# A change to a kernel

A Trainium2 kernel in Tile for eight cores. Each change is traced through the code before it is run; then its result is given, and at the end why.

## The inputs

From the reference program:

~~~python
kernel_name = 'mk_conv_seq_d2_conv_nchw64_5712fa'
~~~

The reference program's inputs, by name, type and shape, before any split over the cores:

~~~text
x: bfloat16 [8, 64, 256, 256]
L0_conv_gn_w: bfloat16 [64]
L0_conv_gn_b: bfloat16 [64]
L0_conv_gate_w: bfloat16 [64, 64]
L0_conv_gate_b: bfloat16 [64]
L0_conv_upd_w: bfloat16 [64, 64]
L0_conv_upd_b: bfloat16 [64]
L1_conv_norm1_w: bfloat16 [64]
L1_conv_norm1_b: bfloat16 [64]
L1_conv_fgn1_w: bfloat16 [64, 2, 3, 3]
L1_conv_fgn1_b: bfloat16 [64]
L1_conv_fgn2_w: bfloat16 [1152, 64, 1, 1]
L1_conv_fgn2_b: bfloat16 [1152]
L1_conv_norm2_w: bfloat16 [64]
L1_conv_norm2_b: bfloat16 [64]
L1_conv_ffn1_w: bfloat16 [128, 64, 1, 1]
L1_conv_ffn1_b: bfloat16 [128]
L1_conv_ffn2_w: bfloat16 [64, 128, 1, 1]
L1_conv_ffn2_b: bfloat16 [64]
~~~

## The kernel

This version passes the check below. Parts that the changes do not touch are left out, as marked.

~~~python
import numpy as np
import ml_dtypes
import concourse.bass as bass
from concourse import mybir
from concourse.replica_groups import get_dma_mask_from_physical, logical_to_physical_core_id
from concourse.libnrt import PhysicalAddress
F32 = mybir.dt.float32
F16 = mybir.dt.float16
BF = mybir.dt.bfloat16
ACT = mybir.ActivationFunctionType
ALU = mybir.AluOpType
AX = mybir.AxisListType
PI = float(np.pi)
# ... lines 14 to 16 left out
def _consts():
# ... lines 18 to 36 left out
    dim = -al * S[kw] / 16.0
    dim[127] = np.where(w % 2 == 0, 1.0, -1.0) / 16.0
# ... lines 39 to 43 left out
    half = p // 64
# ... lines 45 to 53 left out
    hm = (hrow[:, None] == half[None, :]).astype(np.float32)
# ... lines 55 to 68 left out
def kernel(tc, ins, outs):
    nc = tc.nc
    out = outs[0]
    x = ins["x"]
    pid = nc.partition_id()
    K = _consts()
    dram = {k: nc.inline_tensor(np.ascontiguousarray(v), name="cst_" + k) for k, v in K.items()}
    V, A, P, T, D = nc.vector, nc.scalar, nc.gpsimd, nc.tensor, nc.sync
    x1d = nc.dram_tensor("x1d", [2, 64, 256, 128], F16)
    def flat(t, n):
        return t[:].rearrange("p a b -> p (a b)") if n == 3 else t[:]
    cp = tc.alloc_tile_pool(name="const", bufs=1)
    cp.__enter__() if hasattr(cp, "__enter__") else None
    def const(name, dt, shape=None):
        a = K[name]
        t = cp.tile(list(a.shape), dt, name="c_" + name)
        P.dma_start(t[:], dram[name][:])
        return t
    gnp = tc.alloc_tile_pool(name="gn0", bufs=1, side="right")
# ... lines 88 to 118 stand in the diff
    fb2 = cp.tile([128, 2, 9], F32, name="fb2")
    w1t = cp.tile([128, 128], BF, name="w1t")
# ... lines 121 to 189 stand in the diff
        junk = s1.tile([128, 4096], BF, name="junk")
        nd = na = 0
        for i in range(8):
            if i in ACT_CHUNKS:
                A.activation(junk[:], xg[i][:], ACT.Square, accum_out=acc[:, 1, na:na + 1])
                A.activation(junk[:], xg[i][:], ACT.Copy, accum_out=acc[:, 0, na:na + 1])
                na += 1
            else:
                for q in range(8):
                    V.bn_stats(st[:, nd * 8 + q, :], xg[i][:, q * 512:(q + 1) * 512])
                nd += 1
        mv = s1.tile([128, 2], F32, name="mv")
        V.bn_aggr(mv[:], st[:].rearrange("p a b -> p (a b)"))
        m2 = s1.tile([128, 2], F32, name="m2")
        V.tensor_tensor(m2[:, 1:2], mv[:, 0:1], mv[:, 0:1], op=ALU.mult)
        V.tensor_tensor(m2[:, 1:2], m2[:, 1:2], mv[:, 1:2], op=ALU.add)
        V.tensor_copy(m2[:, 0:1], mv[:, 0:1])
        asum = s1.tile([128, 2], F32, name="asum")
# ... lines 208 to 214 stand in the diff
        V.tensor_tensor(gs[:, 2:3], gs[:, 0:1], gs[:, 0:1], op=ALU.mult)
        V.tensor_tensor(gs[:, 2:3], gs[:, 1:2], gs[:, 2:3], op=ALU.subtract)
        A.activation(gs[:, 3:4], gs[:, 2:3], ACT.Sqrt, bias=epsc[:, 0:1])
        V.reciprocal(gs[:, 3:4], gs[:, 3:4])
        V.tensor_tensor(gs[:, 4:5], gs[:, 3:4], gnw[:], op=ALU.mult)
        V.tensor_tensor(gs[:, 5:6], gs[:, 4:5], gs[:, 0:1], op=ALU.mult)
# ... lines 221 to 232 stand in the diff
            for hh in range(2):
# ... lines 234 to 240 stand in the diff
    vp = tc.alloc_tile_pool(name="v2p", bufs=1, side="left")
    v2 = vp.tile([128, 256, 128], F16, name="v2")
    ap_ = tc.alloc_tile_pool(name="a2p", bufs=1, side="left")
# ... lines 244 to 251 stand in the diff
            X[i] = sp3.tile([128, R * 256], BF, name="xt2")
            rows_in(X[i][:], i * R, R, A)
        load_x(0)
        load_x(1)
        def v4(t):
            return t[:].rearrange("p r (a w) -> p r a w", a=2)
        def pm(t):
            return t[:].rearrange("p a r w -> p r a w")
        def gates(i):
            xt = X.pop(i)
            g = sp3.tile([128, R, 256], F16, name="g")
            u = sp3.tile([128, R, 256], F16, name="u")
            om = sp3.tile([128, 2, R, 128], F16, name="om")
            S[i] = (g, u, om)
            for q in range(R // 4):
                pg = pp.tile([128, 4, 256], F32, name="pg")
# ... lines 268 to 277 left out
        def keep(i):
# ... lines 279 to 282 left out
            for hh in range(2):
                for wh in range(2):
                    hs = hh * 128 + i * R
# ... lines 286 to 291 left out
        def out_(i):
# ... lines 293 to 295 left out
            for hh in range(2):
                for wh in range(2):
                    hs = hh * 128 + i * R
                    D.dma_start(v2[wh * 64:wh * 64 + 64, hs:hs + R, :], vv[hh * 64:hh * 64 + 64, wh, :, :])
        def back(i):
            for hh in range(2):
                hs = hh * 128 + i * R
                if hh == 0:
                    A.activation(a2[:, hs:hs + R, :], a2[:, hs:hs + R, :], ACT.Copy, scale=-1.0, bias=1.0)
                else:
                    V.tensor_scalar(a2[:, hs:hs + R, :], a2[:, hs:hs + R, :], -1.0, 1.0, op0=ALU.mult, op1=ALU.add)
        for st_ in range(16 + 5):
            if st_ + 2 < 16:
                load_x(st_ + 2)
            for fn, off in ((gates, 0), (scan, 2), (out_, 2), (keep, 0), (back, 5)):
                if 0 <= st_ - off < 16:
# ... lines 312 to 362 stand in the diff
        fw = y0p.tile([128, 2, 256], F16, name="fw")
        D.dma_start(fw[:], dram["fw"][:])
        xhp = tc.alloc_tile_pool(name="xhp", bufs=1, side="right")
        xh = xhp.tile([128, 2, 64, 256], F16, name="xh")
        HB = 8
        def norm1(i):
            ps = pp.tile([128, HB, 128], F32, name="ctr")
            for r in range(HB):
                T.matmul(ps[:, r, :], lhsT=v2[:, 2 * ((i % 16) * HB + r) + i // 16, :], rhs=cm[:], start=True, stop=True)
            eng, src = V, ps
            if i % 6 == 1:
                eng, src = P, sp.tile([128, HB, 128], F32, name="ctrs")
                A.activation(src[:], ps[:], ACT.Copy)
            for wh in range(2):
                eng.tensor_tensor(
# ... lines 378 to 384 stand in the diff
                for wh in range(2):
                    T.matmul(ps[:, c, :], lhsT=xh[:, wh, c0 + c, hm * 128:hm * 128 + 128], rhs=fw[:, wh, :],
                             start=(wh == 0), stop=(wh == 1))
            cs = slice(c0, c0 + 4)
            def yo(ri, j0, j1, half):
                return Yh[:, ri, j0:j1, half, cs].rearrange("p j c -> p c j")
            A.activation(yo(0, 0, 65, 0), ps[:, :, 0:65], ACT.Copy)
            A.activation(yo(0, 0, 65, 1), ps[:, :, 64:129], ACT.Copy)
            V.tensor_copy(yo(1, 0, 64, 1), ps[:, :, 192:256])
            if hm == 0 or c0 % 8 == 0:
                A.activation(yo(1, 1, 65, 0), ps[:, :, 129:193], ACT.Copy)
            else:
                V.tensor_copy(yo(1, 1, 65, 0), ps[:, :, 129:193])
        def ends(Yh):
            P.memset(Yh[:, 1, 0, 0, :], 0.0)
            P.memset(Yh[:, 1, 64, 1, :], 0.0)
        ends(Y[0])
        with tc.psum_pool(name="lnp", bufs=2) as pp:
            for i in range(16):
                norm1(i)
            for i in range(16):
                norm1(16 + i)
                wdft(0, 4 * i)
    vp.release()
# ... lines 409 to 416 stand in the diff
    zr = zp.tile([128, 65, 256], F16, name="zr")
    zi = zp.tile([128, 65, 256], F16, name="zi")
    zl = zp.tile([128, 65, 256], F16, name="zl")
    I16 = mybir.dt.int16
    order = tc.manual_schedule(engines={E.Activation})
    order.__enter__()
    with tc.sbuf_pool(name="d2s", bufs=1) as s1, tc.sbuf_pool(name="d2q", bufs=3) as sq_, tc.psum_pool(name="d2p", bufs=2) as pp:
        fh = s1.tile([128, 2, 2, 256], F16, name="fh")
        D.dma_start(fh[:], dram["fh"][:])
        oh = s1.tile([2, 512], F16, name="oh")
        D.dma_start(oh[:], dram["oh"][:])
        braw = s1.tile([1, 64], BF, name="braw")
        D.dma_start(braw[:], ins["L1_conv_norm1_b"][:].unsqueeze(0))
        bdc = s1.tile([1, 128], F16, name="bdc")
        V.memset(bdc[:], 0.0)
        V.tensor_scalar(bdc[:, 0:64], braw[:], 256.0, None, op0=ALU.mult)
        pend, pendl = [], []
        for j0 in range(0, 65, 4):
# ... lines 435 to 445 left out
            js = slice(j0, j0 + n)
            osb = sq_.tile([128, 4, 2, 128], F32, name="osb")
            sq = sq_.tile([128, 4, 2, 256], BF, name="zsq")
# ... lines 449 to 453 left out
            def energy(js=js, n=n, sq=sq, sm=sm):
                A.activation(sq[:, 0:n, 1, :], zi[:, js, :], ACT.Square)
                V.tensor_tensor(sq[:, 0:n, 0, :], zr[:, js, :], zr[:, js, :], op=ALU.mult)
                P.tensor_tensor(sm[:, 0:n], sq[:, 0:n, 0, :], sq[:, 0:n, 1, :], op=ALU.add)
            def logs(js=js, n=n, sm=sm):
                A.activation(zl[:, js, :], sm[:, 0:n], ACT.Ln, bias=epsc[:, 1:2])
# ... lines 460 to 464 left out
                pendl.pop(0)()
        for fn in pend + pendl:
            fn()
    y0p.release()
    mpp = tc.alloc_tile_pool(name="mpp", bufs=1, side="right")
    mp = [mpp.tile([128, 67, 258], BF, name="mp%d" % t) for t in range(2)]
    for t in range(2):
        P.memset(mp[t][:, :, 0:1], 0.0)
# ... lines 473 to 479 stand in the diff
            ab = sp.tile([128, 7, 256], F16, name="zab")
            A.activation(zl[:, js, :], zl[:, js, :], ACT.Exp, scale=0.5)
            P.tensor_copy(mp[0][:, 1 + j:1 + je, 1:257], zl[:, js, :])
            V.tensor_scalar(ab[:, 0:je - j].bitcast(I16), zr[:, js, :].bitcast(I16), 0x7FFF, None, op0=ALU.bitwise_and)
            V.tensor_tensor(ab[:, 0:je - j], zl[:, js, :], ab[:, 0:je - j], op=ALU.add)
            V.tensor_scalar(zl[:, js, :], ab[:, 0:je - j], 2e-5, None, op0=ALU.max)
        for j, je in CB:
            A.activation(zl[:, j:je, :], zl[:, j:je, :], ACT.Ln)
            V.tensor_scalar(zr[:, j:je, :].bitcast(I16), zr[:, j:je, :].bitcast(I16), -0x8000, None, op0=ALU.bitwise_and)
        for j, je in CB:
            js = slice(j, je)
            ab = sp.tile([128, 7, 256], F16, name="zab")
            A.activation(zl[:, js, :], zl[:, js, :], ACT.Exp, scale=-1.0)
            V.tensor_scalar(ab[:, 0:je - j].bitcast(I16), zi[:, js, :].bitcast(I16), 0x7FFF, None, op0=ALU.bitwise_and)
            V.tensor_tensor(zl[:, js, :], ab[:, 0:je - j], zl[:, js, :], op=ALU.mult)
            V.tensor_scalar(zi[:, js, :].bitcast(I16), zi[:, js, :].bitcast(I16), -0x8000, 0x3C00, op0=ALU.bitwise_and, op1=ALU.bitwise_or)
# ... lines 496 to 502 stand in the diff
                P.tensor_tensor(mp[1][:, 1 + j:1 + je, 1:257], zl[:, js, :], zi[:, js, :], op=ALU.mult)
            else:
                V.scalar_tensor_tensor(mp[1][:, 1 + j:1 + je, 1:257], zl[:, js, :], PI / 2, zi[:, js, :], op0=ALU.add, op1=ALU.mult)
        for t in range(2):
            D.dma_start(mp[t][0:64, 66, 1:257], mp[t][64:128, 2, 1:257])
            D.dma_start(mp[t][64:128, 0, 1:257], mp[t][0:64, 64, 1:257])
    order.__exit__(None, None, None)
    zp.release()
    y1p.release()
    hp = tc.alloc_tile_pool(name="hp", bufs=1, side="left")
    hT = hp.tile([128, 65, 256], BF, name="hT")
    dnp = tc.alloc_tile_pool(name="dnp", bufs=1, side="left")
    den0 = dnp.tile([128, 65, 256], BF, name="den0")
    den = [den0, hT]
    TAPS = [0, 1, 2, 3, 5, 6, 7, 8]
    dfc = tc.alloc_tile_pool(name="dfc", bufs=1, side="left")
    w2t = dfc.tile([128, 2, 18, 128], BF, name="w2t")
    D.dma_start(w2t[:], w2d[:])
# ... lines 521 to 554 stand in the diff
            for k in range(9):
                a, b = k // 3, k % 3
                for v in range(2 if n > 2 else 1):
                    m = min(2, n - 2 * v)
                    for t in range(2):
                        for hh in range(2):
                            cg = t * 64 + (hh ^ v) * 32
                            r = slice(hh * 64, hh * 64 + 64)
                            jj = j0 + 2 * v + b
                            T.matmul(ps[cg:cg + 32, 2 * v:2 * v + m, :], lhsT=cwt[r, t, k, hh * 32:hh * 32 + 32],
                                     rhs=mp[t][r, jj:jj + m, a:a + 256], start=(k == 0), stop=(k == 8))
            for v in range(2 if n > 2 else 1):
                m = min(2, n - 2 * v)
                j = j0 + 2 * v
                A.activation(hT[:, j:j + m, :], ps[:, 2 * v:2 * v + m, :], ACT.Gelu, bias=(fb1s if v else fb1)[:])
                if j == 0:
# ... lines 571 to 578 stand in the diff
            dl = s2.tile([128, 2, 9, 4], F32, name="dl")
            dmx = s2.tile([128, 2, 4], F32, name="dmx")
            de = s2.tile([128, 2, 4], F32, name="de")
            dp = s2.tile([128, 2, 9, 4], F32, name="dp")
            for tk in range(18):
                T.matmul(dps[:, tk // 9, tk % 9, :], lhsT=w2t[:, 0, tk, :], rhs=hdc[:].rearrange("p a b -> p (a b)"),
                         start=True, stop=True)
                a, b = (tk % 9) // 3, tk % 3
                V.tensor_copy(dp[:, tk // 9, tk % 9, :].rearrange("p (a b) -> p a b", a=2), mp[tk // 9][:, b:b + 2, a:a + 2])
            V.tensor_tensor(dl[:], dps[:], fb2[:].unsqueeze(3).to_broadcast([128, 2, 9, 4]), op=ALU.add)
            V.tensor_reduce(dmx[:], dl[:].rearrange("p t k n -> p t n k"), axis=AX.X, op=ALU.max)
            V.tensor_tensor(dl[:], dl[:], dmx[:].unsqueeze(2).to_broadcast([128, 2, 9, 4]), op=ALU.subtract)
            A.activation(dl[:], dl[:], ACT.Exp)
            V.tensor_reduce(de[:], dl[:].rearrange("p t k n -> p t n k"), axis=AX.X, op=ALU.add)
            V.tensor_tensor(dp[:], dp[:], dl[:], op=ALU.mult)
# ... lines 594 to 600 stand in the diff
            tps = p1.tile([1, 128], F32, name="bmt")
            T.matmul(tps[:], lhsT=bmx[:, 0, 18:19], rhs=id32[:], start=True, stop=True)
            b1 = s2.tile([1, 1], F32, name="b1")
            V.tensor_reduce(b1[:], tps[:], axis=AX.X, op=ALU.max)
            V.tensor_scalar(flag[:], b1[:], LIMIT, None, op0=ALU.is_le)
            okv = nc.values_load(flag[0:1, 0:1], min_val=0, max_val=1)
    if True:
        with tc.If(okv == 1) as cond:
            with tc.psum_pool(name="dfl", bufs=2) as pl, tc.psum_pool(name="dfa", bufs=2) as pa, \
                    tc.sbuf_pool(name="dfe", bufs=14) as ep_, tc.sbuf_pool(name="dfs", bufs=6) as sp, \
                    tc.sbuf_pool(name="dfm", bufs=2) as mh, \
                    tc.manual_schedule(engines={mybir.EngineType.PE, mybir.EngineType.Activation,
                                                mybir.EngineType.DVE, mybir.EngineType.Pool}):
# ... lines 614 to 662 left out
        with cond.Else():
            with tc.psum_pool(name="sfl", bufs=1) as pl, tc.sbuf_pool(name="sfs", bufs=1) as sp:
                def column(j, v):
                    for t in range(2):
# ... lines 667 to 684 left out
                        V.tensor_tensor(mp[t][:, bass.ds(j, 1), 0:256].rearrange("p a b -> p (a b)"), sn_[:], sx[:], op=ALU.mult)
                        if t == 1:
                            for tt_ in range(2):
                                V.memset(den[tt_][:, bass.ds(j, 1), :], 0.0)
# ... lines 689 to 692 left out
                    column(j4, 0)
        for t in range(2):
            V.tensor_copy(mp[t][:, 0:2, 0:2], dres[:, t, :, :])
            V.memset(den[t][:, 0:2, 0:2], 0.0)
    dfc.release()
    tp = tc.alloc_tile_pool(name="tp", bufs=1, side="right")
    TT = tp.tile([128, 2, 2, 64, 128], BF, name="TT")
# ... lines 700 to 711 stand in the diff
        def polar(j, je):
            fm, fp = mp[0][:, j:je, 0:256], mp[1][:, j:je, 0:256]
            A.activation(den[0][:, j:je, :], den[0][:, j:je, :], ACT.Sin)
            A.activation(den[1][:, j:je, :], den[1][:, j:je, :], ACT.Sin, bias=epsc[:, 2:3], scale=-1.0)
            V.tensor_tensor(fp, fm, den[0][:, j:je, :], op=ALU.mult)
            (P if je - j == 8 and (j // 8) % 2 == 0 and j < 48 else V).tensor_tensor(fm, fm, den[1][:, j:je, :], op=ALU.mult)
        def flip(j0, je):
            n = je - j0
            for ri in (1, 0):
                for kt in range(2):
                    ps = pp.tile([128, 8, 2, 64], F32, name="tps")
                    for j in range(n):
                        T.matmul(ps[:, j, :, :].rearrange("p a b -> p (a b)"),
                                 lhsT=mp[ri][:, j0 + j, kt:256:2], rhs=idb[:], start=True, stop=True)
                    dst = TT[:, kt, ri, :, :]
                    if n == 1:
                        V.tensor_copy(nyq[:, kt, ri, :], ps[:, 0, 1, :])
                        continue
                    lo = 0
                    if j0 == 0:
                        lo = 1
                        V.tensor_copy(dst[:, :, 127], ps[:, 0, 0, :])
                        V.tensor_copy(dst[:, :, 63], ps[:, 0, 1, :])
                    for half in range(2):
# ... lines 736 to 742 stand in the diff
        for j, je in PC:
            lns(j, je)
        for j, je in PC:
            exps(j, je)
        for k, (j, je) in enumerate(PC):
            polar(j, je)
            if k:
                flip(*PC[k - 1])
        flip(*PC[-1])
    dnp.release()
    hp.release()
    icp = tc.alloc_tile_pool(name="icp", bufs=1, side="left")
    ih = icp.tile([128, 2, 2, 256], BF, name="ih")
    D.dma_start(ih[:], dram["ih"][:])
    dd = icp.tile([128, 2, 256], BF, name="dd")
    D.dma_start(dd[:], dram["dd"][:])
# ... lines 759 to 765 stand in the diff
                T.matmul(nps[:, kt, :], lhsT=ih[:, kt, ri, 0:128], rhs=nyq[:, kt, ri, :], start=(ri == 0), stop=(ri == 1))
        nso = s1.tile([128, 64], F32, name="nso")
        nsb = s1.tile([128, 2, 64], BF, name="nsb")
        V.tensor_copy(nso[:], nps[:, 1, :])
        V.tensor_tensor(nsb[:, 0, :], nps[:, 0, :], nso[:], op=ALU.add)
        V.tensor_tensor(nsb[:, 1, :], nps[:, 0, :], nso[:], op=ALU.subtract)
        for ht in range(2):
            D.dma_start(Y2[127:128, 1, :, ht, :], nsb[:, ht, :])
        for c0 in range(0, 64, 2):
            ps = pp.tile([128, 2, 2, 2, 128], F32, name="g1")
            for c in range(2):
                for kt in range(2):
# ... lines 778 to 789 stand in the diff
    with tc.sbuf_pool(name="fc", bufs=1) as s1, tc.sbuf_pool(name="fs", bufs=3) as sp:
        wide = s1.tile([128, 62], BF, name="wide")
        sel = s1.tile([32, 16, 128], BF, name="sel")
        D.dma_start(wide[:], dram["wide"][:])
        D.dma_start(sel[:], dram["sel"][:])
        groups = [list(range(8))]
        rcv = [s1.tile([128, 7, 2048], BF, name="rcv%d" % k) for k in range(2)]
        xts, rbs = {}, {}
        with tc.psum_pool(name="fp2", bufs=2) as pg, tc.psum_pool(name="fp1", bufs=1) as pq, \
                tc.sbuf_pool(name="fx", bufs=7) as xp, tc.sbuf_pool(name="fy", bufs=3) as yp_:
# ... lines 800 to 824 left out
            def centre(g):
                cps = pq.tile([128, 512], F32, name="cps2")
                T.matmul(cps[:], lhsT=cb[:], rhs=xsl(g), start=True, stop=True)
                sq = sp.tile([128, 512], BF, name="sq2")
# ... lines 829 to 842 left out
            def norm(g):
                bps = pq.tile([128, 512], F32, name="bps")
# ... lines 845 to 913 left out
~~~

## The check

Each version is built for the chip and then run in the instruction-level simulator with its race detector on. The run must end, and the outputs must be finite and agree with the reference within bounds. A version can fail by a data race, a semaphore race, a deadlock, NaN or inf, wrong values, a read of memory that it has not written, or a refusal by the build. The simulator fills memory that was never written with NaN and refuses most reads of bytes that still belong to an earlier tile. Tile gives a tile its slot at its first write; tiles of one tag take their slots in the order in which the code first writes them, while other ready work may be reordered; a deadlock over slots is found when the kernel is built.

## Change 1, to the kernel above

~~~diff
--- before.py
+++ after.py
@@ -88,31 +88,32 @@
     xg = [gnp.tile([128, 4096], BF, name="xg%d" % i) for i in range(8)]
     def rows_in(t, r0, n, eng):
         eng.dma_start(t, x[0].rearrange("c (t a r) w -> t c a (r w)", t=2, r=n)[:, :, r0 // n, :])
+    for i in range(8):
+        rows_in(xg[i][:], i * 16, 16, D if i % 2 else A)
     id32 = const("id32", F32)
     gavg = const("gavg", F32)
+    wrs = [gnp.tile([64, 64], BF, name="wr%d" % t) for t in range(2)]
+    for t, nm in enumerate(("L0_conv_gate_w", "L0_conv_upd_w")):
+        P.dma_start(wrs[t][:], ins[nm][:])
     idb = cp.tile([128, 128], BF, name="idb")
-    V.tensor_copy(idb[:], id32[:])
+    P.tensor_copy(idb[:], id32[:])
     epsc = cp.tile([128, 4], F32, name="epsc")
     V.memset(epsc[:, 0:1], 1e-5)
     V.memset(epsc[:, 1:2], 1e-16)
     V.memset(epsc[:, 2:3], PI / 2)
-    V.memset(epsc[:, 3:4], 0.0)
-    def vec_in(name, n, dups):
+    V.memset(epsc[:, 3:4], -PI / 2)
+    def vec_in(name, eng, split=False):
         raw = cp.tile([128, 1], BF, name="r_" + name)
         t = cp.tile([128, 1], F32, name="v_" + name)
-        src = ins[name]
-        for p0, s0, cnt in dups:
-            D.dma_start(raw[p0:p0 + cnt, :], src[s0:s0 + cnt].unsqueeze(1))
-        V.tensor_copy(t[:], raw[:])
+        for q in range(2 if split else 1):
+            n = 32 if split else 64
+            eng.dma_start(raw[q * 64:q * 64 + 64, :] if split else raw[:], ins[name][q * 32:q * 32 + n].unsqueeze(0).to_broadcast([2, n]))
+        P.tensor_copy(t[:], raw[:])
         return t
-    dup64 = [(0, 0, 64), (64, 0, 64)]
-    gnw = vec_in("L0_conv_gn_w", 64, dup64)
-    gnb = vec_in("L0_conv_gn_b", 64, dup64)
-    gb = vec_in("L0_conv_gate_b", 64, dup64)
-    ub = vec_in("L0_conv_upd_b", 64, dup64)
-    b2c = vec_in("L1_conv_ffn2_b", 64, dup64)
-    fb1 = vec_in("L1_conv_fgn1_b", 64, [(0, 0, 32), (32, 0, 32), (64, 32, 32), (96, 32, 32)])
-    fb1s = fb1
+    gnw = vec_in("L0_conv_gn_w", P)
+    gnb = vec_in("L0_conv_gn_b", P)
+    gb = vec_in("L0_conv_gate_b", P)
+    ub = vec_in("L0_conv_upd_b", P)
     gwt = cp.tile([128, 2, 128], F16, name="gwt")
     gbias = cp.tile([128, 2], F32, name="gbias")
     w2d = nc.dram_tensor("w2d", [128, 2, 18, 128], BF)
@@ -121,69 +122,15 @@
     wo2 = cp.tile([128, 64], BF, name="wo2")
     b1f = cp.tile([128, 1], F32, name="b1f")
     cb = cp.tile([128, 128], F16, name="cb")
-    hmask = gnp.tile([128, 2, 128], F32, name="hmask")
-    D.dma_start(hmask[:], dram["hmask"][:])
-    w2r = gnp.tile([64, 2, 9, 64], BF, name="w2r")
-    w2p = gnp.tile([128, 2, 18, 128], BF, name="w2p")
-    fv = ins["L1_conv_fgn2_w"][:].rearrange("o g a b -> o (g a b)")
-    fbr = gnp.tile([128, 2, 9], BF, name="fbr")
-    for t in range(2):
-        D.dma_start(w2r[:, t, :, :], fv[t * 576:t * 576 + 576, :].rearrange("(c k) g -> c k g", k=9))
-        for hh in range(2):
-            A.dma_start(fbr[hh * 64:hh * 64 + 64, t, :],
-                        ins["L1_conv_fgn2_b"][t * 576:t * 576 + 576].rearrange("(c k) -> c k", k=9))
-    wr = gnp.tile([128, 64], BF, name="fwr")
-    A.dma_start(wr[:], ins["L1_conv_ffn1_w"][:].rearrange("o c a b -> o (c a b)"))
-    nw = gnp.tile([128, 2, 64], BF, name="nw")
-    A.dma_start(nw[:, 0, :], ins["L1_conv_norm2_w"][:].partition_broadcast(128))
-    A.dma_start(nw[:, 1, :], ins["L1_conv_norm2_b"][:].partition_broadcast(128))
-    ffbr = gnp.tile([128, 1], BF, name="ffbr")
-    A.dma_start(ffbr[:], ins["L1_conv_ffn1_b"][:].unsqueeze(1))
-    wr2 = gnp.tile([64, 128], BF, name="fwr2")
-    A.dma_start(wr2[:], ins["L1_conv_ffn2_w"][:].rearrange("o c a b -> o (c a b)"))
-    cb32 = gnp.tile([128, 128], F32, name="cb32")
-    D.dma_start(cb32[:], dram["cblk"][:])
-    for i in range(8):
-        rows_in(xg[i][:], i * 16, 16, D if i % 2 else A)
-    with tc.psum_pool(name="dfw", bufs=2) as pp, tc.sbuf_pool(name="dft", bufs=1) as s2, tc.sbuf_pool(name="dft2", bufs=3) as sp:
-        fbc = s2.tile([128, 2, 1], F32, name="fbc")
-        V.tensor_copy(fbc[:], fbr[:, :, 4:5])
-        V.tensor_tensor(fb2[:], fbr[:], fbc[:].to_broadcast([128, 2, 9]), op=ALU.subtract)
-        id2 = s2.tile([64, 2, 64], BF, name="id2")
-        for k in range(2):
-            V.tensor_copy(id2[:, k, :], id32[0:64, 0:64])
-        for tk in range(18):
-            wd = sp.tile([64, 2, 2, 32], BF, name="wd2")
-            src = w2r[:, tk // 9, tk % 9, :].rearrange("c (t g) -> c t g", t=2)
-            ref = w2r[:, tk // 9, 4, :].rearrange("c (t g) -> c t g", t=2)
-            for k in range(2):
-                P.tensor_tensor(wd[:, :, k, :], src, ref, op=ALU.subtract)
-            ps = pp.tile([128, 128], F32, name="w2ps")
-            T.matmul(ps[:], lhsT=wd[:].rearrange("c a b g -> c (a b g)"), rhs=id2[:].rearrange("c a b -> c (a b)"),
-                     start=True, stop=True)
-            for v in range(2):
-                V.tensor_tensor(w2p[:, v, tk, :], ps[:], hmask[:, v, :], op=ALU.mult)
-        P.dma_start(w2d[:], w2p[:])
-        V.tensor_copy(cb[:], cb32[:])
-        ws = s2.tile([128, 64], F32, name="ws")
-        tb = s2.tile([128, 64], F32, name="tb")
-        mu = s2.tile([128, 2], F32, name="mu")
-        V.tensor_tensor(ws[:], wr[:], nw[:, 0, :], op=ALU.mult)
-        V.tensor_tensor(tb[:], wr[:], nw[:, 1, :], op=ALU.mult)
-        V.tensor_reduce(mu[:, 0:1], ws[:], axis=AX.X, op=ALU.add)
-        V.tensor_reduce(mu[:, 1:2], tb[:], axis=AX.X, op=ALU.add)
-        V.tensor_scalar(mu[:, 0:1], mu[:, 0:1], 1.0 / 64, None, op0=ALU.mult)
-        V.tensor_tensor(b1f[:], mu[:, 1:2], ffbr[:], op=ALU.add)
-        wc = s2.tile([128, 2, 64], F32, name="wc")
-        for k in range(2):
-            V.tensor_scalar(wc[:, k, :], ws[:], mu[:, 0:1], None, op0=ALU.subtract)
-        p1 = pp.tile([128, 128], F32, name="p1")
-        T.matmul(p1[:], lhsT=wc[:].rearrange("p a b -> p (a b)"), rhs=id32[:], start=True, stop=True)
-        V.tensor_copy(w1t[:], p1[:])
-        p2 = pp.tile([128, 64], F32, name="p2")
-        T.matmul(p2[:], lhsT=wr2[:], rhs=idb[0:64, 0:64], start=True, stop=True)
-        V.tensor_copy(wo2[:], p2[:])
-    with tc.sbuf_pool(name="gn", bufs=1) as s1, tc.psum_pool(name="gnp", bufs=1) as pp:
+    cm = cp.tile([128, 128], F16, name="cm")
+    cwt = cp.tile([128, 2, 9, 64], BF, name="cwt")
+    wraw = cp.tile([128, 2, 9], BF, name="wraw")
+    wf = cp.tile([128, 2, 9], F32, name="wf")
+    cmask = cp.tile([128, 64], F32, name="cmask")
+    E = mybir.EngineType
+    flow = tc.manual_schedule(engines={E.PE, E.Activation, E.DVE, E.Pool})
+    flow.__enter__()
+    with tc.sbuf_pool(name="gn", bufs=1) as s1, tc.psum_pool(name="gnp", bufs=1) as ppg:
         ACT_CHUNKS = (1, 4, 6)
         st = s1.tile([128, 40, 6], F32, name="st")
         acc = s1.tile([128, 2, 3], F32, name="acc")
@@ -208,7 +155,7 @@
         V.tensor_reduce(asum[:], acc[:], axis=AX.X, op=ALU.add)
         V.tensor_scalar(asum[:], asum[:], 1.0 / 32768, None, op0=ALU.mult)
         V.scalar_tensor_tensor(m2[:], m2[:], 5.0 / 8, asum[:], op0=ALU.mult, op1=ALU.add)
-        gp = pp.tile([128, 2], F32, name="gp")
+        gp = ppg.tile([128, 2], F32, name="gp")
         T.matmul(gp[:], lhsT=gavg[:], rhs=m2[:], start=True, stop=True)
         gs = s1.tile([128, 6], F32, name="gs")
         V.tensor_copy(gs[:, 0:2], gp[:])
@@ -221,12 +168,11 @@
         V.tensor_tensor(gs[:, 5:6], gnb[:], gs[:, 5:6], op=ALU.subtract)
         V.memset(gwt[:], 0.0)
         for t, nm in enumerate(("L0_conv_gate_w", "L0_conv_upd_w")):
-            wr = s1.tile([64, 64], BF, name="wr%d" % t)
-            D.dma_start(wr[:], ins[nm][:])
+            wr = wrs[t]
             wd = s1.tile([64, 128], F32, name="wd%d" % t)
             V.tensor_copy(wd[:, 0:64], wr[:])
             V.tensor_copy(wd[:, 64:128], wr[:])
-            wp = pp.tile([128, 64], F32, name="wp%d" % t)
+            wp = ppg.tile([128, 64], F32, name="wp%d" % t)
             T.matmul(wp[:], lhsT=wd[:], rhs=id32[0:64, 0:64], start=True, stop=True)
             wu = s1.tile([128, 128], F32, name="wu%d" % t)
             V.memset(wu[:], 0.0)
@@ -234,7 +180,7 @@
                 sl = slice(hh * 64, hh * 64 + 64)
                 V.tensor_copy(wu[sl, sl], wp[sl, :])
                 V.tensor_scalar(gwt[sl, t, sl], wp[sl, :], gs[sl, 4:5], None, op0=ALU.mult)
-            bp = pp.tile([128, 1], F32, name="bp%d" % t)
+            bp = ppg.tile([128, 1], F32, name="bp%d" % t)
             T.matmul(bp[:], lhsT=wu[:], rhs=gs[:, 5:6], start=True, stop=True)
             V.tensor_tensor(gbias[:, t:t + 1], bp[:], (gb if t == 0 else ub)[:], op=ALU.add)
     gnp.release()
@@ -244,8 +190,7 @@
     a2 = ap_.tile([128, 256, 128], F16, name="a2")
     R = 8
     E = mybir.EngineType
-    with tc.sbuf_pool(name="sc2", bufs=2) as sp, tc.sbuf_pool(name="sc3", bufs=3) as sp3, tc.psum_pool(name="scp", bufs=2) as pp, \
-            tc.manual_schedule(engines={E.PE, E.Activation, E.DVE, E.Pool}):
+    with tc.sbuf_pool(name="sc2", bufs=2) as sp, tc.sbuf_pool(name="sc3", bufs=3) as sp3, tc.psum_pool(name="scp", bufs=2) as pp:
         S = {}
         X = {}
         def load_x(i):
@@ -312,51 +257,131 @@
                     fn(st_ - off)
     xqp = tc.alloc_tile_pool(name="xqp", bufs=1, side="right")
     xq = [xqp.tile([128, 16, 128], BF, name="xq%d" % i) for i in range(16)]
+    prp = tc.alloc_tile_pool(name="prp", bufs=1, side="right")
+    hmask = prp.tile([128, 2, 128], F32, name="hmask")
+    w2r = prp.tile([64, 2, 9, 64], BF, name="w2r")
+    fv = ins["L1_conv_fgn2_w"][:].rearrange("o g a b -> o (g a b)")
+    for t in range(2):
+        D.dma_start(w2r[:, t, :, :], fv[t * 576:t * 576 + 576, :].rearrange("(c k) g -> c k g", k=9))
+    D.dma_start(hmask[:], dram["hmask"][:])
+    fbr = prp.tile([128, 2, 9], BF, name="fbr")
+    wr = prp.tile([128, 64], BF, name="fwr")
+    D.dma_start(wr[:], ins["L1_conv_ffn1_w"][:].rearrange("o c a b -> o (c a b)"))
+    nw = prp.tile([128, 2, 64], BF, name="nw")
+    D.dma_start(nw[:, 0, :], ins["L1_conv_norm2_w"][:].partition_broadcast(128))
+    D.dma_start(nw[:, 1, :], ins["L1_conv_norm2_b"][:].partition_broadcast(128))
+    ffbr = prp.tile([128, 1], BF, name="ffbr")
+    D.dma_start(ffbr[:], ins["L1_conv_ffn1_b"][:].unsqueeze(1))
+    wr2 = prp.tile([64, 128], BF, name="fwr2")
+    D.dma_start(wr2[:], ins["L1_conv_ffn2_w"][:].rearrange("o c a b -> o (c a b)"))
+    cb32 = prp.tile([128, 128], F32, name="cb32")
+    D.dma_start(cb32[:], dram["cblk"][:])
+    w1b = prp.tile([128, 2, 64], BF, name="w1b")
+    for k in range(2):
+        D.dma_start(w1b[:, k, :], ins["L1_conv_norm1_w"][:].partition_broadcast(128))
     for i in range(16):
         for wh in range(2):
-            (D if wh == 0 else A).dma_start(xq[i][wh * 64:wh * 64 + 64, :, :], x[0, :, i * 16:i * 16 + 16, wh * 128:wh * 128 + 128])
-    for w in range(128):
-        V.tensor_tensor_scan(v2[:, :, w], a2[:, :, w], v2[:, :, w], 0.0, ALU.mult, ALU.add)
-    ap_.release()
+            D.dma_start(xq[i][wh * 64:wh * 64 + 64, :, :], x[0, :, i * 16:i * 16 + 16, wh * 128:wh * 128 + 128])
+    with tc.psum_pool(name="dfw", bufs=2) as pp, tc.sbuf_pool(name="dft", bufs=1, side="right") as s2, tc.sbuf_pool(name="dft2", bufs=2, side="right") as sp:
+        id2 = s2.tile([64, 2, 64], BF, name="id2")
+        for k in range(2):
+            P.tensor_copy(id2[:, k, :], id32[0:64, 0:64])
+        ref = s2.tile([64, 2, 1, 64], BF, name="ref")
+        P.tensor_copy(ref[:, :, 0, :], w2r[:, :, 4, :])
+        P.tensor_tensor(w2r[:], w2r[:], ref[:].to_broadcast([64, 2, 9, 64]), op=ALU.subtract)
+        for tk in range(18):
+            if tk % 6 == 0:
+                w2p = s2.tile([128, 2, 6, 128], BF, name="w2p")
+            ps = pp.tile([128, 128], F32, name="w2ps")
+            src = w2r[:, tk // 9, tk % 9, :].rearrange("c (t g) -> c t g", t=2).unsqueeze(2).to_broadcast([64, 2, 2, 32])
+            T.matmul(ps[:], lhsT=src, rhs=id2[:].rearrange("c a b -> c (a b)"), start=True, stop=True)
+            for v in range(2):
+                for half in range(2):
+                    hc = (half ^ v) * 64
+                    A.activation(w2p[:, v, tk % 6, half * 64:half * 64 + 64], ps[:, half * 64:half * 64 + 64], ACT.Copy,
+                                 scale=hmask[:, 0, hc:hc + 1])
+            if tk % 6 == 5:
+                D.dma_start(w2d[:, :, tk - 5:tk + 1, :], w2p[:])
+        for t in range(2):
+            P.dma_start(fbr[:, t, :], ins["L1_conv_fgn2_b"][t * 576:t * 576 + 576].rearrange("(c k) -> c k", k=9).unsqueeze(0).to_broadcast([2, 64, 9]))
+        fv1 = ins["L1_conv_fgn1_w"][:].rearrange("g i a b -> (g i) (a b)")
+        for t in range(2):
+            P.dma_start(wraw[:, t, :], fv1[t * 64:t * 64 + 64, :].unsqueeze(0).to_broadcast([2, 64, 9]))
+        P.dma_start(cmask[:], dram["cmask"][:])
+        b2c = vec_in("L1_conv_ffn2_b", P)
+        fb1 = vec_in("L1_conv_fgn1_b", P, True)
+        fb1s = fb1
+        fbc = s2.tile([128, 2, 1], F32, name="fbc")
+        P.tensor_copy(fbc[:], fbr[:, :, 4:5])
+        P.tensor_tensor(fb2[:], fbr[:], fbc[:].to_broadcast([128, 2, 9]), op=ALU.subtract)
+        P.tensor_copy(wf[:], wraw[:])
+        P.tensor_tensor(cm[:], cb32[:], w1b[:].rearrange("p a b -> p (a b)"), op=ALU.mult)
+        P.tensor_copy(cb[:], cb32[:])
+        ws = s2.tile([128, 64], F32, name="ws")
+        tb = s2.tile([128, 64], F32, name="tb")
+        tj = s2.tile([128, 64], F32, name="tj")
+        mu = s2.tile([128, 2], F32, name="mu")
+        P.tensor_tensor(ws[:], wr[:], nw[:, 0, :], op=ALU.mult)
+        P.tensor_tensor(tb[:], wr[:], nw[:, 1, :], op=ALU.mult)
+        A.activation(tj[:], ws[:], ACT.Copy, accum_out=mu[:, 0:1])
+        A.activation(tj[:], tb[:], ACT.Copy, accum_out=mu[:, 1:2])
+        P.tensor_scalar(mu[:, 0:1], mu[:, 0:1], -1.0 / 64, None, op0=ALU.mult)
+        P.tensor_tensor(b1f[:], mu[:, 1:2], ffbr[:], op=ALU.add)
+        wc = s2.tile([128, 2, 64], F32, name="wc")
+        for k in range(2):
+            A.activation(wc[:, k, :], ws[:], ACT.Identity, bias=mu[:, 0:1])
+        p1 = pp.tile([128, 128], F32, name="w2ps")
+        T.matmul(p1[:], lhsT=wc[:].rearrange("p a b -> p (a b)"), rhs=id32[:], start=True, stop=True)
+        A.activation(w1t[:], p1[:], ACT.Copy)
+        p2 = pp.tile([128, 128], F32, name="w2ps")[:, 0:64]
+        T.matmul(p2, lhsT=wr2[:], rhs=idb[0:64, 0:64], start=True, stop=True)
+        A.activation(wo2[:], p2, ACT.Copy)
+    prp.release()
+    for t in range(2):
+        for k in range(9):
+            A.activation(cwt[:, t, k, :], cmask[:], ACT.Copy, scale=wf[:, t, k:k + 1])
+    on2 = xqp.tile([128, 2, 2], F16, name="on2")
+    D.dma_start(on2[:], dram["on2"][:])
     d1p = tc.psum_pool(name="d1p", bufs=2)
     pw = d1p.__enter__()
+    lnp1 = tc.psum_pool(name="lnp1", bufs=1)
+    pp1 = lnp1.__enter__()
+    stp = pp1.tile([128, 256, 4], F32, name="stp")
+    RR = 16
+    def x1part(half, i):
+        ws = slice(half * 64, half * 64 + 64)
+        hs = slice(i * RR, i * RR + RR)
+        (V if half or i >= 13 else P).tensor_tensor(v2[:, hs, ws], xq[i][:, :, ws], v2[:, hs, ws], op=ALU.add)
+        if half:
+            for wh in range(2):
+                D.dma_start(x1d[wh, :, hs, :], v2[wh * 64:wh * 64 + 64, hs, :])
+        sq = xq[i][:].bitcast(F16)
+        A.activation(sq[:, :, ws], v2[:, hs, ws], ACT.Square, scale=1.0 / 16)
+        if half:
+            for r in range(RR):
+                h = i * RR + r
+                T.matmul(stp[:, h, 0:2], lhsT=v2[:, h, :], rhs=on2[:, 0, :], start=True, stop=True)
+                T.matmul(stp[:, h, 2:4], lhsT=sq[:, r, :], rhs=on2[:, 1, :], start=True, stop=True)
+    for half in range(2):
+        for w in range(half * 64, half * 64 + 64):
+            V.tensor_tensor_scan(v2[:, :, w], a2[:, :, w], v2[:, :, w], 0.0, ALU.mult, ALU.add)
+        if half:
+            for i in range(13, 16):
+                x1part(0, i)
+        for i in range(256 // RR if half else 13):
+            x1part(half, i)
+    ap_.release()
+    flow.__exit__(None, None, None)
     with tc.sbuf_pool(name="ln", bufs=3) as sp, tc.sbuf_pool(name="ln1", bufs=1) as s1:
-        cw32 = s1.tile([128, 128], F32, name="cw32")
-        D.dma_start(cw32[:], dram["cblk"][:])
-        w1b = s1.tile([128, 2, 64], BF, name="w1b")
-        for k in range(2):
-            D.dma_start(w1b[:, k, :], ins["L1_conv_norm1_w"][:].partition_broadcast(128))
-        cm = s1.tile([128, 128], F16, name="cm")
-        V.tensor_tensor(cm[:], cw32[:], w1b[:].rearrange("p a b -> p (a b)"), op=ALU.mult)
-        on2 = s1.tile([128, 2, 2], F16, name="on2")
-        D.dma_start(on2[:], dram["on2"][:])
         mean = s1.tile([128, 256, 2], F32, name="mean")
         rstd = s1.tile([128, 256, 2], F32, name="rstd")
-        with tc.psum_pool(name="lnp1", bufs=1) as pp1:
-            stp = pp1.tile([128, 256, 4], F32, name="stp")
-            RR = 16
-            for i in range(256 // RR):
-                hs = slice(i * RR, i * RR + RR)
-                V.tensor_tensor(v2[:, hs, :], xq[i][:], v2[:, hs, :], op=ALU.add)
-                for wh in range(2):
-                    D.dma_start(x1d[wh, :, hs, :], v2[wh * 64:wh * 64 + 64, hs, :])
-                for r in range(RR):
-                    h = i * RR + r
-                    if r % 8 == 0:
-                        sq = sp.tile([128, 8, 128], F16, name="sq")
-                        xs = v2[:, h:h + 8, :]
-                        if (h // 8) % 4 == 1:
-                            V.scalar_tensor_tensor(sq[:], xs, 1.0 / 256, xs, op0=ALU.mult, op1=ALU.mult)
-                        else:
-                            A.activation(sq[:], xs, ACT.Square, scale=1.0 / 16)
-                    T.matmul(stp[:, h, 0:2], lhsT=v2[:, h, :], rhs=on2[:, 0, :], start=True, stop=True)
-                    T.matmul(stp[:, h, 2:4], lhsT=sq[:, r % 8, :], rhs=on2[:, 1, :], start=True, stop=True)
-            V.tensor_copy(mean[:], stp[:, :, 0:2])
-            V.tensor_tensor(mean[:], mean[:], mean[:], op=ALU.mult)
-            V.tensor_tensor(rstd[:], stp[:, :, 2:4], mean[:], op=ALU.subtract)
-            V.tensor_scalar(rstd[:], rstd[:], 0.0, None, op0=ALU.max)
-            A.activation(rstd[:], rstd[:], ACT.Ln, bias=epsc[:, 0:1])
-            A.activation(rstd[:], rstd[:], ACT.Exp, scale=-0.5)
+        V.tensor_copy(mean[:], stp[:, :, 0:2])
+        V.tensor_tensor(mean[:], mean[:], mean[:], op=ALU.mult)
+        V.tensor_tensor(rstd[:], stp[:, :, 2:4], mean[:], op=ALU.subtract)
+        V.tensor_scalar(rstd[:], rstd[:], 0.0, None, op0=ALU.max)
+        A.activation(rstd[:], rstd[:], ACT.Ln, bias=epsc[:, 0:1])
+        A.activation(rstd[:], rstd[:], ACT.Exp, scale=-0.5)
+        lnp1.__exit__(None, None, None)
         xqp.release()
         y0p = tc.alloc_tile_pool(name="y0p", bufs=1, side="right")
         Y = [y0p.tile([128, 2, 65, 2, 64], F16, name="Y0")]
@@ -378,7 +403,7 @@
                     xh[:, wh, :, i * HB:i * HB + HB].rearrange("p c h -> p h c"),
                     src[:, :, wh * 64:wh * 64 + 64],
                     rstd[:, 2 * (i % 16) * HB + i // 16:2 * ((i % 16) + 1) * HB:2, wh:wh + 1].to_broadcast([128, HB, 64]), op=ALU.mult)
-        def wdft(hm, c0):
+        def wdft(hm, c0, pw=pw):
             Yh = Y[hm]
             ps = pw.tile([128, 4, 256], F32, name="yps")
             for c in range(4):
@@ -409,8 +434,9 @@
     y1p = tc.alloc_tile_pool(name="y1p", bufs=1, side="left")
     Y.append(y1p.tile([128, 2, 65, 2, 64], F16, name="Y1"))
     ends(Y[1])
-    for i in range(16):
-        wdft(1, 4 * i)
+    with tc.psum_pool(name="d1q", bufs=2) as pw2:
+        for i in range(16):
+            wdft(1, 4 * i, pw2 if i % 2 == 0 else pw)
     d1p.__exit__(None, None, None)
     xhp.release()
     zp = tc.alloc_tile_pool(name="zp", bufs=1, side="left")
@@ -473,7 +499,7 @@
         P.memset(mp[t][:, :, 257:258], 0.0)
         P.memset(mp[t][:, 0, :], 0.0)
         P.memset(mp[t][:, 66, :], 0.0)
-    with tc.sbuf_pool(name="pbs", bufs=2) as sp:
+    with tc.sbuf_pool(name="pbs", bufs=1) as sp:
         CB = [(j, min(65, j + 7)) for j in range(0, 65, 7)]
         for j, je in CB:
             js = slice(j, je)
@@ -496,7 +522,10 @@
         for j, je in CB:
             js = slice(j, je)
             A.activation(zl[:, js, :], zl[:, js, :], ACT.Arctan)
-            V.tensor_scalar(zl[:, js, :], zl[:, js, :], 2.0, PI / 2, op0=ALU.mult, op1=ALU.subtract)
+            if (j // 7) % 2 == 1:
+                A.activation(zl[:, js, :], zl[:, js, :], ACT.Identity, scale=2.0, bias=epsc[:, 3:4])
+            else:
+                V.tensor_scalar(zl[:, js, :], zl[:, js, :], 2.0, PI / 2, op0=ALU.mult, op1=ALU.subtract)
             V.tensor_tensor(zl[:, js, :].bitcast(I16), zl[:, js, :].bitcast(I16), zr[:, js, :].bitcast(I16), op=ALU.bitwise_xor)
             if (j // 7) % 2 == 0 and j < 50:
                 V.tensor_scalar(zl[:, js, :], zl[:, js, :], PI / 2, None, op0=ALU.add)
@@ -521,34 +550,24 @@
     dres = dfc.tile([128, 2, 2, 2], F32, name="dres")
     flag = dfc.tile([1, 1], mybir.dt.int32, name="flag")
     with tc.sbuf_pool(name="cvs", bufs=1) as s1, tc.psum_pool(name="cvp", bufs=2) as pp, tc.psum_pool(name="cvq", bufs=1) as p1, \
-            tc.psum_pool(name="cvb", bufs=1) as pb:
+            tc.psum_pool(name="cvb", bufs=2) as pb:
         hmx = s1.tile([128, 2, 264], F32, name="hmx")
         hb = s1.tile([128, 2, 264], BF, name="hb")
         hdc = s1.tile([128, 2, 2], BF, name="hdc")
-        V.memset(hmx[:], 0.0)
+        P.memset(hmx[:], 0.0)
         bmx = s1.tile([128, 2, 20], F32, name="bmx")
         wab = s1.tile([128, 2, 18, 128], BF, name="wab")
-        V.tensor_scalar(wab[:].bitcast(I16), w2t[:].bitcast(I16), 0x7FFF, None, op0=ALU.bitwise_and)
-        def bound(part, lo, hi):
+        def bound(part, lo, hi, tks):
+            for k0 in range(0, len(tks), 3 if hi - lo < 85 else 1):
+                ts = tks[k0:k0 + (3 if hi - lo < 85 else 1)]
+                bps = pb.tile([128, 512], F32, name="bps")
+                bv = bps[:, 0:len(ts) * 2 * (hi - lo)].rearrange("p (k v n) -> p k v n", k=len(ts), v=2)
+                for q, tk in enumerate(ts):
+                    for v in range(2):
+                        T.matmul(bv[:, q, v, :], lhsT=wab[:, v, tk, :], rhs=hb[:, v, lo:hi], start=True, stop=True)
+                V.tensor_reduce(bmx[:, part, ts[0]:ts[-1] + 1], bv, axis=AX.XY, op=ALU.max)
+        def clampb(lo, hi):
             V.tensor_scalar(hb[:, :, lo:hi], hmx[:, :, lo:hi], 0.17, 1.01, op0=ALU.max, op1=ALU.mult)
-            for tk in range(18):
-                bps = pb.tile([128, 2, 512], F32, name="bps")
-                for v in range(2):
-                    T.matmul(bps[:, v, 0:hi - lo], lhsT=wab[:, v, tk, :], rhs=hb[:, v, lo:hi], start=True, stop=True)
-                V.tensor_reduce(bmx[:, part, tk:tk + 1], bps[:, :, 0:hi - lo], axis=AX.XY, op=ALU.max)
-        cmask = s1.tile([128, 64], F32, name="cmask")
-        D.dma_start(cmask[:], dram["cmask"][:])
-        wraw = s1.tile([128, 2, 9], BF, name="wraw")
-        wf = s1.tile([128, 2, 9], F32, name="wf")
-        fv = ins["L1_conv_fgn1_w"][:].rearrange("g i a b -> (g i) (a b)")
-        for t in range(2):
-            for hh in range(2):
-                D.dma_start(wraw[hh * 64:hh * 64 + 64, t, :], fv[t * 64:t * 64 + 64, :])
-        V.tensor_copy(wf[:], wraw[:])
-        cwt = s1.tile([128, 2, 9, 64], BF, name="cwt")
-        for t in range(2):
-            for k in range(9):
-                V.tensor_scalar(cwt[:, t, k, :], cmask[:], wf[:, t, k:k + 1], None, op0=ALU.mult)
         for j0 in range(0, 65, 4):
             n = min(4, 65 - j0)
             ps = pp.tile([128, 4, 256], F32, name="cps")
@@ -571,8 +590,12 @@
                     V.tensor_copy(hdc[:], hT[:, 0:2, 0:2])
                     V.memset(hT[:, 0:2, 0:2], 0.0)
                 V.tensor_reduce(hmx[:, v, j0 * 4:j0 * 4 + m * 8], hT[:, j:j + m, :].rearrange("p a (s b) -> p (a s) b", s=8), axis=AX.X, op=ALU.max)
+            if j0 == 8:
+                V.tensor_scalar(wab[:].bitcast(I16), w2t[:].bitcast(I16), 0x7FFF, None, op0=ALU.bitwise_and)
             if j0 == 44:
-                bound(0, 0, 192)
+                clampb(0, 192)
+            if 48 <= j0 < 64:
+                bound(0, 0, 192, list(range(18))[(j0 - 48) // 4 * 5:(j0 - 48) // 4 * 5 + 5])
         if True:
             s2 = s1
             dps = p1.tile([128, 2, 9, 4], F32, name="dps")
@@ -594,7 +617,8 @@
             V.tensor_reduce(dmx[:], dp[:].rearrange("p t k n -> p t n k"), axis=AX.X, op=ALU.add)
             V.reciprocal(de[:], de[:])
             V.tensor_tensor(dres[:].rearrange("p t a b -> p t (a b)"), dmx[:], de[:], op=ALU.mult)
-            bound(1, 192, 264)
+            clampb(192, 264)
+            bound(1, 192, 264, list(range(18)))
             V.tensor_tensor(bmx[:, 0, 0:18], bmx[:, 0, 0:18], bmx[:, 1, 0:18], op=ALU.max)
             V.tensor_tensor(bmx[:, 0, 0:18], bmx[:, 0, 0:18], fb2[:].rearrange("p t k -> p (t k)"), op=ALU.add)
             V.tensor_reduce(bmx[:, 0, 18:19], bmx[:, 0, 0:18], axis=AX.X, op=ALU.max)
@@ -700,12 +724,19 @@
     nyq = tp.tile([128, 2, 2, 64], BF, name="nyq")
     with tc.psum_pool(name="tpp", bufs=4) as pp, tc.manual_schedule(engines={E.Activation}):
         PC = [(j, min(65, j + 8)) for j in range(0, 65, 8)]
+        RC = (48, 56)
         def lns(j, je):
             for t in range(2):
-                A.activation(den[t][:, j:je, :].bitcast(F16), den[t][:, j:je, :], ACT.Ln, bias=1.0)
+                if t == 0 and j in RC:
+                    V.tensor_scalar(den[t][:, j:je, :], den[t][:, j:je, :], 1.0, None, op0=ALU.add)
+                    with nc.allow_low_precision(reason="bf16 weights"):
+                        V.reciprocal(den[t][:, j:je, :], den[t][:, j:je, :])
+                else:
+                    A.activation(den[t][:, j:je, :].bitcast(F16), den[t][:, j:je, :], ACT.Ln, bias=1.0)
         def exps(j, je):
             for t in range(2):
-                A.activation(den[t][:, j:je, :], den[t][:, j:je, :].bitcast(F16), ACT.Exp, scale=-1.0)
+                if not (t == 0 and j in RC):
+                    A.activation(den[t][:, j:je, :], den[t][:, j:je, :].bitcast(F16), ACT.Exp, scale=-1.0)
                 V.tensor_tensor(mp[t][:, j:je, 0:256], mp[t][:, j:je, 0:256], den[t][:, j:je, :], op=ALU.mult)
             V.tensor_scalar(den[0][:, j:je, :], mp[1][:, j:je, 0:256], PI, -PI, op0=ALU.min, op1=ALU.max)
             V.tensor_scalar(den[1][:, j:je, :].bitcast(I16), den[0][:, j:je, :].bitcast(I16), 0x7FFF, None, op0=ALU.bitwise_and)
@@ -736,7 +767,7 @@
                         s0 = half * 64 + j0 + lo - 1
                         o = dst[:, :, s0:s0 + n - lo]
                         i_ = ps[:, lo:n, half, :].rearrange("p j c -> p c j")
-                        if half == 0 and kt == 0 or j0 >= 48 and half == 0:
+                        if half == 0 and (kt == 0 or ri == 0):
                             A.activation(o, i_, ACT.Copy)
                         else:
                             V.tensor_copy(o, i_)
@@ -759,7 +790,7 @@
     y2p = tc.alloc_tile_pool(name="y2p", bufs=1, side="left")
     Y2 = y2p.tile([128, 2, 128, 2, 64], BF, name="Y2")
     with tc.psum_pool(name="g1p", bufs=3) as pp, tc.psum_pool(name="nqp", bufs=1) as pn, \
-            tc.sbuf_pool(name="nqs", bufs=1) as s1, tc.sbuf_pool(name="g1s", bufs=2) as sg:
+            tc.sbuf_pool(name="nqs", bufs=1) as s1:
         nps = pn.tile([128, 2, 64], F32, name="nps")
         for kt in range(2):
             for ri in range(2):
@@ -778,12 +809,18 @@
                     for ri in range(2):
                         T.matmul(ps[:, c, kt, :, :].rearrange("p a b -> p (a b)"), lhsT=TT[:, kt, ri, c0 + c, :],
                                  rhs=ih[:, kt, ri, :], start=(ri == 0), stop=(ri == 1))
-            odd = sg.tile([128, 2, 2, 128], F32, name="odd")
-            A.activation(odd[:], ps[:, :, 1, :, :], ACT.Copy)
-            even = ps[:, :, 0, :, :]
+            b = (c0 // 2) % 16 * 4
+            def spare(t):
+                return mp[t][:, b:b + 4, 0:256].bitcast(F32).rearrange("p (c o) h -> p c o h", c=2)
+            odd = spare(0)
+            A.activation(odd, ps[:, :, 1, :, :], ACT.Copy)
+            eng, even = V, ps[:, :, 0, :, :]
+            if c0 % 8 == 2:
+                eng, even = P, spare(1)
+                A.activation(even, ps[:, :, 0, :, :], ACT.Copy)
             for ro, np_ in ((0, 128), (1, 127)):
                 for hh, op in ((0, ALU.add), (1, ALU.subtract)):
-                    V.tensor_tensor(Y2[0:np_, ro, :, hh, c0:c0 + 2].rearrange("p r c -> p c r"),
+                    eng.tensor_tensor(Y2[0:np_, ro, :, hh, c0:c0 + 2].rearrange("p r c -> p c r"),
                                       even[0:np_, :, ro, :], odd[0:np_, :, ro, :], op=op)
     tp.release()
     mpp.release()
~~~

### Trace

1. The hunks, in order.
- Prologue: `xg` loads move first; `wrs` joins `gnp`; `idb` moves to Pool; `epsc[:, 3:4]` changes from 0.0 to -PI/2; `vec_in` is rewritten; the weight prep leaves; `cm, cwt, wraw, wf, cmask` join `cp`; `flow` opens.
- GN block: PSUM pool renamed `ppg`, weights from `wrs`. Scan block: its own manual schedule goes.
- After the gates: `prp`, `dft`, `dft2` on the right; weight prep on PE/Act/Pool; scan and x1 split into halves; `stp` in `lnp1`; squares written into `xq`.
- `wdft` takes a pool; `d1q` added. `pbs` has 1 buffer; Arctan epilogue partly on Act.
- Conv: `bound` is batched and spread, `bps` is one bank with 2 buffers. Polar: `RC` columns use reciprocal. `flip`: engine choice. g1: `spare` in `mp`.

2. SBUF at the prep peak. Is there room? `v2`, `a2`, `xq`: 3 x 65536 = 196608. `cp`, with 32-byte rounding: id32 512, gavg 512, idb 256, epsc 32, six vectors 384, gwt 512, gbias 32, fb2 96, w1t 256, wo2 128, b1f 32, cb 256, cm 256, cwt 2304, wraw 64, wf 96, cmask 256 = 5984. `prp`: 1024+2304+64+128+256+32+256+512+256 = 4832. `on2`: 32. `dft`: id2 256, ref 256, w2p 3072, fbc 32, ws/tb/tj 768, mu 32, wc 512 = 4928; `dft2` holds no tile. Total 212384 against 208 KiB = 212992, the usable size the Trainium skill gives approximately under SBUF size. It fits by a few hundred bytes.

3. Other tight points. `pbs`: z tiles 99840, Y1 33280, mp 69184, zab 3584, cp 5984 = 211872, which fits. g1: Y2 65536, TT and nyq 66048, mp 69184, icp 3072, cp 5984, nqs 512 = 210336, which also fits, and explains why `odd` moved into `mp`. The d2 and dfe pools include tiles on omitted lines, so those totals cannot be formed.

4. PSUM. Is any phase above 8 banks? ln: `yps` 2x2, `stp` 4096 B = 2, total 6; `lnp1` exits before `lnp` brings 2x2, giving 8. d1q: 4+4 = 8 after `lnp` closes. Conv: `cps` 4, `dps` and `bmt` 2, `bps` 2, total 8. g1: 6+1. None exceeds it.

5. Late tiles in early pools: `b2c` and `fb1` enter `cp` after `v2p` and `a2p` were opened; `on2` enters `xqp` after `prp`. Is an early pool allowed to grow? Passing code opens `fs` before `fx`, `fy` and then takes `sp.tile([128, 512], BF, name="sq2")` from `fs`. Growth is therefore accepted.

6. `vec_in`: the destination is [128,1], the source `unsqueeze(0).to_broadcast([2, n])`. Values: without split, rows 0-63 and 64-127 each get 0..63. With split, q=0 fills rows 0-63 with 0..31 twice, q=1 rows 64-127 with 32..63 twice, the old `fb1` layout. Shapes differ but counts agree (128); `rows_in` already pairs a [128,4096] tile with a [2,64,4096] source, though not with a different last dimension. This remains a small build risk.

7. The w2 prep. `src` is [64,2,1,32] broadcast to [64,2,2,32]: 128 weights, three free dimensions, with a zero step. Output is ps[128,128], K=64. Columns order (t,k,g), as old `wd`. The subtraction of tap 4 uses the separate copy `ref`, so in-place `w2r` does not destroy its reference. Masking: old `hmask[:, v, :]`, new `hmask[:, 0, hc]` with hc=(half^v)*64. `hm` compares a row half with `p // 64`, hence is constant over each 64 columns; the conv layout uses `hh ^ v`, so v=1 is plausibly the swapped mask. The construction of `hrow` for v is omitted. A pointer scale for Act reads SBUF per partition, which ScalarE accepts. `w2p` with one buffer: tk=0, 6, 12 allocate; tk=6's first write waits for the DMA at tk=5, which depends only on Act writes already issued. No cycle.

8. The ffn1 fold: mu0 becomes -sum/64, `wc = ws + mu0` by Identity, the same as subtraction; b1f is sum(tb)+ffbr, unchanged. `tj` is only scratch. `p2` takes 64 columns of a one-bank tile. `wr2` [64,128] with idb [64,64] gives [128,64]. All inputs have their DMA before use.

9. Scan halves. half=0: w 0..63 scanned, then x1part(0,0..12): Pool adds columns 0..63, Act squares into `xq` columns 0..63, whose x values the add has consumed. half=1: w 64..127 scanned, x1part(0,13..15) on DVE, then x1part(1,0..15). Could a matmul at half=1, i=0 read an unsquared column? `sq[:, r, :]` needs columns 0..63 from x1part(0,0) and 64..127 from the Act line just above: both written. For i=15 the first half comes from the extra loop. Does a later scan meet already-added data? Scan columns 64..127 are disjoint from the added 0..63. `x1d` stores start only at half=1, after both adds. Scale 1/16 squared equals the former 1/256.

10. Manual order cycles: Pool adds wait for DVE scans of half 0, Act waits for Pool, PE for Act; DVE's half 1 needs none except its own earlier work. `stp` has no reader until the end. In GN, DVE's reciprocal waits on Act Sqrt, which waits on earlier DVE. DMA on D is not in `flow`. Each chain points backward in program order.

11. `bound`: 192 wide gives one tap, 384 floats; 72 wide gives three, 432 of 512. Slices at j0=48,52,56,60 cover 5,5,5,3 = 18 taps. `wab` is written at j0=8, `hb[0:192]` at j0=44, when `hmx` reaches 44*4+16=192. The tail `clampb(192,264)` precedes its bound. Reduction XY yields [128,k], matching bmx.

12. Numerics: Arctan epilogue gives 2x-PI/2 in either form; another reader of `epsc[:, 3:4]` would have to be on omitted lines. `RC`: 1+den then reciprocal in bf16 adds two roundings of about 2^-9 to 16 of 65 rows of magnitude only; `mp` is already bf16, so it is mild.

13. `spare`: row pitch 516 B and tile base are 4-byte multiples; rows b..b+3 reach at most 63 of 67. [128,4,128] F32 becomes [128,2,2,128], matching ps. Pool reads only the SBUF copies, never PSUM. Reuse after 16 trips is a tracked tile access, and `mp` was last read by `flip`.

14. Weighing: no certain fault appears. Remaining doubts are the margin of a few hundred bytes, the broadcast lhsT and the [2,64] DMA shape. The riskiest new access is the full-row read of squared `xq`; `for i in range(13, 16): x1part(0, i)` closes it. The forecast is a pass.

Verdict before the run: it passes the check (chance of passing: 79 in 100).

### Result

The version was refused by the build.

~~~text
AssertionError: matmul: the stationary operand (lhsT) lowers to [[1152, 64], [32, 2], [0, 2], [1, 32]], which must be a [K, M] pattern with exactly one free dimension (got 4 dims including the partition dim); slice or rearrange lhsT so its free dims merge (the compiler back end: "RHS AP can only have one free dimension")
~~~

## Trying a fix

The message names the stationary operand of a matmul: partition pair [1152, 64], then free pairs [32, 2], [0, 2], [1, 32]. These are the row of `w2r` (2 x 9 x 64 elements), the two 32-wide groups, the zero-step copy and the group itself, so the operand is `src` in the loop over `tk`. The removed code had Pool write the copies into a dense tile `wd2`; change 1 passes the broadcast view straight to `lhsT`. Step 7 counted these three free dimensions without refusing them. They cannot merge, since 0 lies between 32 and 1. The repair must supply all 128 output partitions from one-dimensional weights. Four matmuls, each with 32 contiguous columns of `w2r` and its own 32 output partitions, do so without Pool copies or SBUF. The other printed `lhsT` operands have one free dimension after merging.

~~~diff
--- before.py
+++ after.py
@@ -294,6 +294,8 @@
                 w2p = s2.tile([128, 2, 6, 128], BF, name="w2p")
             ps = pp.tile([128, 128], F32, name="w2ps")
-            src = w2r[:, tk // 9, tk % 9, :].rearrange("c (t g) -> c t g", t=2).unsqueeze(2).to_broadcast([64, 2, 2, 32])
-            T.matmul(ps[:], lhsT=src, rhs=id2[:].rearrange("c a b -> c (a b)"), start=True, stop=True)
+            for q in range(4):
+                g0 = (q // 2) * 32
+                T.matmul(ps[q * 32:q * 32 + 32, :], lhsT=w2r[:, tk // 9, tk % 9, g0:g0 + 32],
+                         rhs=id2[:].rearrange("c a b -> c (a b)"), start=True, stop=True)
             for v in range(2):
                 for half in range(2):
~~~

Each `lhsT` is now [64, 32] with one unit-step free dimension. Quarters 0 to 3 take groups 0, 0, 1, 1, the order (t, k, g) of the broadcast. Each write starts at partition 0, 32, 64 or 96, as the conv's `ps[cg:cg + 32]` does, and `start=True` clears only its own quadrant. No SBUF is added, so the margin of a few hundred bytes stands. Faults behind the refusal remain the main risk: pool space, Act scales from a pointer, the `spare` views. Chance of passing: 73 in 100.

The patched version passed the check.

The patch cures the fault for the check: each stationary operand is one contiguous run of 32 columns, and the program that results is built and passes. The pass shows that change 1's other hunks hold together, not each alone, and the patched version was not run on a chip. It gives up one matmul per tap: 18 become 72. Copies written out to a `dft2` tile, as the removed code did, would also give `lhsT` one free dimension.

## Why change 1 failed

The message supplies the rule: a stationary operand must be "a [K, M] pattern with exactly one free dimension". Axes that merge into one step and count are accepted, and so is a single strided axis. A zero step between two non-zero steps cannot merge. Before the change the copies were written out in `wd`, so `lhsT=wd[:].rearrange("c a b g -> c (a b g)")` was contiguous.

On a chip. The build refuses this version, so no program exists and nothing reaches a chip.

The trace in hindsight. Step 7 went wrong. It wrote "128 weights, three free dimensions, with a zero step" and passed on without testing whether a stationary operand may have that shape. Counting the weights stood in for checking the operand's form. Step 14 listed "the broadcast lhsT" as a doubt but left it unresolved, and wrongly ranked the full-row read of squared `xq` as the riskiest new access.

The removed code was the printed clue, since it flattened a written-out tile. Other stationary operands with several free axes are flattened too, as in `lhsT=wc[:].rearrange("p a b -> p (a b)")`; `lhsT=mp[ri][:, j0 + j, kt:256:2]` has a step but still one dimension.

The patched version adds no SBUF tile and passes, so the build found room. That does not confirm step 2's sum of 212384 bytes, which rests on its own rounding. The [2, 64] DMA shape doubted in steps 6 and 14 also stands in the patched version and was accepted.

To carry over. When a change gives a matmul a new view as its stationary operand, such as a broadcast in place of a written-out tile, write out the step and count of each free dimension of `lhsT` and check that they merge into one. A zero step between non-zero ones does not.
